# A change to a kernel

A Trainium2 kernel in raw Bass. Each change is traced through the code before it is run; then its result is given, and at the end why.

## The inputs

The reference program's inputs, by name, type and shape:

~~~text
x: float32 [2048, 64]
adj: int32 [2048, 2048]
L0_gnn_W: float32 [64, 64]
L0_gnn_a: float32 [128, 1]
L1_gnn_W: float32 [64, 64]
L1_gnn_a: float32 [128, 1]
L2_gnn_W: float32 [2, 64, 64]
L2_gnn_lin_w: float32 [2, 128, 32]
L2_gnn_lin_b: float32 [2, 32]
L2_gnn_attn: float32 [2, 32, 1]
L2_gnn_mlp_w: float32 [192, 64]
L2_gnn_mlp_b: float32 [64]
L3_gnn_w_k: float32 [64, 8]
L3_gnn_w_q: float32 [64, 8]
~~~

## The kernel

This version passes the check below. Parts that the changes do not touch are left out, as marked.

~~~python
import math
from contextlib import ExitStack
import concourse.bass as bass
from concourse import mybir
P = 128
N = 2048
F = 64
NB = N // P
CH = 1024
NCH = N // CH
CB = CH // P
HB = CB // 2
BANK = 512
U = 4
GAT = 4
# ... lines 16 to 18 left out
WIN = 32
# ... lines 20 to 22 left out
SPAN = WIN * EXPS * 128 * (1 - 2.0 ** -12)
SLOPE = 0.2
FIX = GAT
REACH = 8.1
LEAN = 5.5 * 128
PARTS = 3
KR = PARTS * PARTS * EMB
# ... lines 30 to 32 left out
for _name, _width in (("ident", P), ("center", P), ("pick", 2), ("wt", GAT * 2 * (F + 2)),
                      ("half", 2), ("win", WIN), ("wTt", GAT * P), ("av", GAT * 2), ("lwT", 2 * P), ("atv", 2),
# ... lines 35 to 41 left out
def program(nc, xT_d, cst_d, late_d, adjT_d, out_d):
# ... lines 43 to 46 left out
    with ctx:
        def sb(name, shape, dt=f32):
            return ctx.enter_context(nc.sbuf_tensor(name, shape, dt))
        def ps(name, shape):
            return ctx.enter_context(nc.psum_tensor(name, shape, f32))
        def sem(name):
            return ctx.enter_context(nc.semaphore(name))
# ... lines 54 to 57 left out
        prob = big[:, 0:4 * N].bitcast(f32).rearrange("p (u n) -> p u n", u=U)
# ... lines 59 to 61 left out
        aB = sb("aB", [P, N])
        KQ = wB[:].bitcast(bf16).rearrange("p (c t n) -> p c t n", c=NCH, t=2)
        accf = aB
        row3 = sb("row3", [PARTS, CH], bf16)
# ... lines 66 to 74 left out
        wt = const("wt").rearrange("p (l k) -> p l k", l=GAT)
        wt4 = const("wt").rearrange("p (l h f) -> p l h f", l=GAT, h=2)
        half = const("half")
        mw = const("mw").rearrange("p (t f) -> p t f", t=3)
        wkq, mb, win = const("wkq"), const("mb"), const("win")
        restore = const("restore")
        wTt = const("wTt")[0:F].rearrange("p (l k) -> p l k", l=GAT)
        av = const("av")[0:F].rearrange("p (l t) -> p l t", l=GAT)
        lwT = const("lwT")[0:32].rearrange("p (l k) -> p l k", l=2)
        atv, lbv = const("atv")[0:32], const("lbv")[0:32]
# ... lines 85 to 90 stand in the diff
        mhalf = sb("mhalf", [P, CB])
        lnS = sb("lnS", [P, 1])
        cb = sb("cb", [P, 2])
        x = sb("x", [P, NCH, BANK])
        xq = sb("xq", [P, NCH, BANK])
        hq = sb("hq", [P, NCH, BANK])
        g = sb("g", [P, NCH, BANK])
        h0 = sb("h0", [P, NCH, BANK])
        h1 = sb("h1", [P, NCH, BANK])
        sS = sb("sS", [P, BANK])
# ... lines 101 to 107 left out
        sq = sb("sq", [P, NCH, BANK])
        Wh = [sb(f"Wh{k}", [P, NB, F]) for k in range(2)]
        level = sb("level", [P, NB, WIN], bf16)
        gridz = sb("gridz", [P, NB, WIN])
        code = gridz[:].rearrange("p b w -> p (b w)")
        uv = [sb(f"uv{k}", [P, NB, 2]) for k in range(2)]
        v8 = [sb(f"v8{k}", [P, NB]) for k in range(2)]
        v2 = [sb(f"v2{k}", [P, NB]) for k in range(2)]
        vext = sb("vext", [P, 2])
        rowx = sb("rowx", [2, 1])
        diag2 = sb("diag2", [2, 2])
        rng = sb("rng", [P, 4])
        wsq = sb("wsq", [F, FIX])
        normsq = sb("normsq", [P, FIX])
        norm = sb("norm", [P, FIX])
        bound = sb("bound", [P, FIX])
        step = sb("step", [P, FIX])
# ... lines 125 to 130 stand in the diff
        rr = sb("rr", [P, NB])
        ff = sb("ff", [P, NB])
        ffk = sb("ffk", [P, NB])
        wS = sb("wS", [P, CB])
        r1 = sb("r1", [P, CB])
        r2 = sb("r2", [P, CB])
        w3 = sb("w3", [P, NB, PARTS], bf16)
        kq = sb("kq", [P, CB, 2, EMB])
        kqr = sb("kqr", [P, CB, 2, EMB])
        parts = sb("parts", [P, CB, 2, PARTS, EMB], bf16)
# ... lines 141 to 149 left out
        X = [ps(f"X{k}", [P, CH]) for k in range(2)]
        PROD = [ps(f"PROD{k}", [P, BANK]) for k in range(2)]
        S = ps("S", [P, BANK])
        M = ps("M", [P, BANK])
# ... lines 154 to 163 left out
        consts = sem("consts")
# ... lines 165 to 181 left out
        wrow_ready = sem("wrow_ready")
        wB_psum = sem("wB_psum")
        wB_ready = sem("wB_ready")
# ... lines 185 to 192 left out
        wsquare_ready = sem("wsquare_ready")
        reachsq_ready = sem("reachsq_ready")
        reach_ready = sem("reach_ready")
        wsq_ready = sem("wsq_ready")
        norm_psum = sem("norm_psum")
        normsq_ready = sem("normsq_ready")
        norm_ready = sem("norm_ready")
        top_psum = sem("top_psum")
# ... lines 201 to 206 stand in the diff
        p_free = sem("p_free")
        p_added = sem("p_added")
        prod_done = sem("prod_done")
        s_copied = sem("s_copied")
        p_copied = sem("p_copied")
        sum_psum = sem("sum_psum")
        rec_ready = sem("rec_ready")
        rec_psum = sem("rec_psum")
# ... lines 215 to 246 left out
        zT_psum = sem("zT_psum")
        y_ready = sem("y_ready")
        out_ready = sem("out_ready")
        TURN = [(PROD[0], PROD[1]), (M, PROD[1])]
        LOWER = [(M, S), (M, PROD[1])]
        LAG = 5
        back = [X[0][:, BANK:CH], M[:]]
        ADD_BEHIND = ({3: (1,), 6: (4,), 8: (5,), 12: (10,)}, {3: (1,), 5: (2, 3), 7: (4,)})
# ... lines 255 to 261 stand in the diff
            return ((0, 1, 4, 5, 10), (0, 1, 2, 3, 4))[c_all % NCH]
        def first_sum(c_all):
            return next(k for k in range(1, NB, 2) if k not in added(c_all))
        def added_by(c_all, k):
            return ADDS * (c_all - 1) + max(added(c_all).index(k), 1)
        def kept(c, k):
            return att[c][:, (k + CB) % NB if c == 0 else k, :]
        def blocks(c, hh):
            return slice(CB * c + HB * hh, CB * c + HB * (hh + 1))
# ... lines 271 to 279 stand in the diff
            return (X[1][:, 0:BANK] if n % 2 == 0 else M, EB[n % 2])[hh]
        def slot(n):
            return stage[:, SLOT_OF[n], :] if SLOT_OF[n] < 8 else aB[:, CH:N].bitcast(i32)
        def uses(n):
            return sum(1 for m in range(n + 1) if SLOT_OF[m] == SLOT_OF[n])
        def by_dve(n):
            return n < NB and n % 3 == 0
        def copies_by_dve(n):
# ... lines 288 to 294 left out
        def feat(hh):
            return slice(F * hh, F * (hh + 1))
        def cols(c):
            return slice(c * CH, (c + 1) * CH)
        def half_cols(c, hh):
            return slice(c * CH + hh * BANK, c * CH + (hh + 1) * BANK)
# ... lines 301 to 310 left out
                sp.dma_start(slot(n), adjT_d[b * P:(b + 1) * P, cols(n // NB)]).then_inc(ld_adj[SLOT_OF[n]], 16)
            sp.dma_start(late[:], late_d).then_inc(ld_late, 16)
            for c in range(NCH):
                sp.wait_ge(out_ready, c + 1)
                sp.dma_start(out_d[c], x[:, c, :]).then_inc(st_out, 16)
            sp.wait_ge(st_out, 16 * NCH)
        @block.gpsimd
        def _(pool):
# ... lines 319 to 324 stand in the diff
            pool.memset(Kst[:], 0.0).then_inc(consts, 1)
            pool.wait_ge(consts, N_C)
            n_root = [0]
            def inverse_root(dst, src):
                n_root[0] += 1
                pool.wait_ge(var_ready, n_root[0])
                pool.tensor_tensor(dst, src, mhalf[:], ALU.pow).then_inc(r_ready, 1)
            def below_one(c):
                pool.tensor_scalar(xq[:, c, :], x[:, c, :], -1.0, None, ALU.add).then_inc(xq_ready, 1)
            def mix_terms(c):
                pool.wait_ge(h0_ready, c + 1)
                pool.tensor_scalar(xq[:, c, :], h0[:, c, :], SLOPE, -(1 - SLOPE), ALU.mult, ALU.add).then_inc(xq_ready, 1)
# ... lines 337 to 341 left out
            pool.tensor_tensor(norm[:], normsq[:], mhalf[:, 0:FIX], ALU.pow).then_inc(norm_ready, 1)
# ... lines 343 to 358 left out
        def _(act):
            act.dma_start(cst[:], cst_d).then_inc(ld_c, 16)
            act.wait_ge(consts, N_C)
# ... lines 362 to 364 left out
            def w_row(n):
                act.wait_ge(wrow_psum, n + 1)
                act.activation(row3[:], EB[n % 2][:].bitcast(bf16)[0:PARTS, :], ACT.Copy).then_inc(wrow_ready, 1)
            def w_broadcast(n):
                c = n % 2
                act.wait_ge(wB_psum, n + 1)
                for hh in range(2):
                    act.activation(wB[:, half_cols(c, hh)], row_bank(n, hh)[:], ACT.Copy).then_inc(wB_ready, 1)
# ... lines 373 to 391 stand in the diff
                act.wait_ge(prod_done, NCH * l + c + 1)
                act.activation(pS, PROD[c][:], ACT.Copy).then_inc(p_copied, 1)
            def elu_exp(l, c):
                n = NCH * l + c
                act.wait_ge(om_ready, n + 1)
                if 1 <= n <= 4:
                    act.wait_ge(x_new, n)
                elif 5 <= n <= 6:
                    act.wait_ge(h_ready, n - 4)
                elif n == 7:
                    act.wait_ge(mlp_psum, 1)
                if l < 2:
                    ins = act.activation(eo, om, ACT.Exp)
                else:
                    ins = act.activation(eo, om, ACT.Exp, bias=lnS[:, 0:1])
# ... lines 407 to 422 left out
            def adjacency8(n):
                b, part = n % NB, cols(n // NB)
                act.wait_ge(adj_ready, n + 1)
                act.activation(adj[:, b, part], nadj[:, b, part], ACT.Identity, bias=1.0,
# ... lines 427 to 431 left out
            adjacency8(4)
            adjacency8(5)
            w_row(1)
            w_broadcast(1)
            for n in range(7, NB):
                if not by_dve(n):
                    adjacency8(n)
            for l in range(GAT):
# ... lines 440 to 447 stand in the diff
                    w_row(2 * l + 1)
                for k in range(NB):
                    exponential(l, 0, k)
                    if l == 0 and k % 2 and k < 12:
                        adjacency8(NB + 3 + k)
                        adjacency8(NB + 4 + k)
                    if l == 0 and k == 13:
# ... lines 455 to 460 stand in the diff
                    exponential(l, 1, k)
                    if k == 1:
                        sum_copy(l, 0)
                    if k == 6:
                        elu_exp(l, 0)
                    if k == 11 and l < 2:
                        square(2 * l + 2)
                    if k == 11 and l == 3:
                        square(2 * GAT - 2)
# ... lines 470 to 479 left out
            def stored(c, k):
                s = NB * c + k
                act.wait_ge(s_ready, s + 1)
                act.activation(kept(c, k), X[s % 2][:], ACT.Copy).then_inc(s_stored, 1)
            def lower_row(c):
                act.wait_ge(low_psum, c + 1)
                for b in range(2):
                    act.activation(accf[:, half_cols(c, b)], LOWER[c][b][:], ACT.Copy).then_inc(low_ready, 1)
            def attention(c, k):
                act.wait_ge(s_lowered, NB * c + k + 1)
                act.activation(kept(c, k), kept(c, k), ACT.Exp).then_inc(a_ready, 1)
# ... lines 491 to 495 left out
            def reciprocal_copy(c):
                act.wait_ge(rowrec_psum, c + 1)
                act.activation(recB[c], (M, X[0])[c][:, 0:BANK], ACT.Copy).then_inc(recB_ready, 1)
# ... lines 499 to 505 left out
            square(2 * GAT - 1)
# ... lines 507 to 536 left out
        def _(pe):
            pe.wait_ge(consts, N_C)
# ... lines 539 to 547 left out
            for l in range(GAT):
# ... lines 549 to 552 left out
            def repeat(bank_of, count):
                for _ in range(count):
                    pe.matmul(bank_of[:, 0:BANK], bigI[:], nadj[:, 0, 0:BANK], start=True, stop=True)
            def centre(n):
# ... lines 557 to 559 left out
                elif n % 2 == 0:
# ... lines 561 to 593 left out
            def w_rows(n):
                c = n % 2
                pe.wait_ge(w3_ready, n + 1)
                for b in range(CB):
                    last = pe.transpose(EB[c][:].bitcast(bf16)[0:PARTS, b * P:(b + 1) * P], w3[:, CB * c + b, :], identb[:])
                last.then_inc(wrow_psum, 1)
            def w_broadcast(n):
                c = n % 2
                pe.wait_ge(wrow_ready, n + 1)
                for hh in range(2):
                    last = pe.matmul(row_bank(n, hh)[:], ones3[:], row3[:, hh * BANK:(hh + 1) * BANK], start=True, stop=True)
# ... lines 605 to 610 stand in the diff
                    last = pe.matmul(EB[c][feat(hh), bb * P:(bb + 1) * P], col, ident, start=True, stop=True)
                last.then_inc(rb_psum, 1)
            def reach_row():
                pe.wait_ge(vext_ready, 1)
                pe.wait_ge(p_copied, 5)
                pe.transpose(PROD[0][0:2, 0:P], vext[:], ident).then_inc(vrow_psum, 1)
            def reach_spread():
                pe.wait_ge(diag_ready, 1)
                pe.matmul(PROD[0][:, 0:2], onef2[:], diag2[:], start=True, stop=True).then_inc(range_psum, 1)
            def early_levels(l, lo, hi):
                pe.wait_ge(level_ready, 2 * l)
                pe.wait_ge(wh_ready, 2 * (2 * l + 1))
                for jb in range(lo, hi):
                    for q in range(4):
                        pe.matmul(M[WIN * q:WIN * (q + 1), :], level[:, jb, :],
                                  adj[:, jb, q * BANK:(q + 1) * BANK], start=jb == 0, stop=False)
            def top_levels(l):
                pe.wait_ge(level_ready, 2 * l + 1)
                pe.wait_ge(wB_ready, 2 * (2 * l + 1))
                for jb in range(CB if l else 0, NB):
# ... lines 631 to 633 left out
                    for q in range(4):
                        last = pe.matmul(M[WIN * q:WIN * (q + 1), :], level[:, jb, :],
                                         adj[:, jb, q * BANK:(q + 1) * BANK], start=jb == 0, stop=jb == NB - 1)
                if l:
                    last.then_inc(top_psum, 1)
                if l == 2:
                    root_broadcast(0)
                elif l:
                    repeat(X[0], 4)
# ... lines 643 to 649 stand in the diff
                else:
                    pe.wait_ge(adj8_act, copies_by_act(NB * c + jb))
                for q in range(2 * c, 2 * c + 2):
                    last = pe.matmul(M[WIN * q:WIN * (q + 1), :], level[:, jb, :],
# ... lines 654 to 663 stand in the diff
            def mask(l, c, k):
                t = NB * (NCH * l + c) + k
                pe.wait_ge(x_written, t + 1)
                for hh in range(2):
                    for side in range(2):
                        last = pe.matmul(X[t % 2][feat(side), hh * BANK:(hh + 1) * BANK], bigI[:, feat(side)],
                                         nadj[:, k, half_cols(c, hh)], start=False, stop=True, skip_group_check=True)
                last.then_inc(x_masked, 1)
            def products(l, c, k):
                t = NB * (NCH * l + c) + k
                pe.wait_ge(p_ready, t + 1)
                for hh in range(2):
                    last = pe.matmul(PROD[c][feat(hh), :], Wh[l % 2][:, k, :], prob[:, t % U, hh * BANK:(hh + 1) * BANK],
# ... lines 677 to 681 left out
            def sums(l, c, k):
# ... lines 683 to 690 left out
                for strip in range(4):
                    tile, hh = t - 1 + strip // 2, strip % 2
                    src = acc[c] if tile == t - 1 and k - 1 in added(c_all) else prob[:, tile % U, :]
                    last = pe.matmul(S[32 * strip:32 * strip + 32, :], onesf[:, 0:32],
                                     src[:, hh * BANK:(hh + 1) * BANK], start=k == first_sum(c_all),
# ... lines 696 to 709 left out
            def mlp(c):
# ... lines 711 to 713 left out
                for k, src in enumerate((h0, h1)):
# ... lines 715 to 738 left out
            def key_rows(c):
                pe.wait_ge(kst_ready, c + 1)
                for t, st in enumerate((Kst, Qst)):
# ... lines 742 to 751 left out
            pe.matmul(X[1][:, 0:FIX], onesf[0:F, 0:1].broadcast_to([F, P]), wsq[:], start=True,
# ... lines 753 to 755 left out
            for n in range(NCH):
                w_rows(n)
                w_broadcast(n)
            for l in range(GAT):
                top_levels(l)
                if l:
                    w_rows(2 * l + 1)
                repeat(M, 17 if l else 8)
# ... lines 764 to 770 stand in the diff
                    for p in range(NB // 2):
                        k = 2 * p
                        if p == 0 and l == 2:
                            pe.wait_ge(h0_ready, c + 1)
                        if c and p == NB // 2 - 1:
                            pe.wait_ge(p_ready, NB * (NCH * l + c + 1))
                            sums(l, c, k + 1)
                            products(l, c, k)
# ... lines 779 to 781 left out
                        if l == 0 and c == 0:
                            products(0, 0, k)
                            products(0, 0, k + 1)
                            if p == 6:
                                shift_products(0, 2, 4)
# ... lines 787 to 795 left out
                            continue
                        for i in range(2):
                            products(l, c, k + i)
                            if p < NB // 2 - 1:
                                mask(l, c, k + 2 + i)
                            else:
                                mask(l, 1, i)
                        sums(l, c, k + 1)
# ... lines 804 to 810 stand in the diff
                            total(l, 0)
                        if p == 1:
                            reciprocal_rows(l, 0)
                        if l < 2:
                            if p == 4:
                                centre(2 * l + 2)
                            if p == 5:
                                variances(2 * l + 2)
# ... lines 819 to 837 left out
                if l == 3:
                    repeat(X[0], 2)
# ... lines 840 to 842 left out
                if l < 2:
# ... lines 844 to 851 left out
                    repeat(X[0], 2)
                if l == 2:
# ... lines 854 to 857 left out
                    repeat(X[0], 4)
            def score(s):
# ... lines 860 to 862 left out
                for hh in range(2):
                    pe.matmul(X[s % 2][:, hh * BANK:(hh + 1) * BANK], bigI[:], nadj[:, jb, half_cols(c, hh)],
                              start=True, stop=False)
                for hh in range(2):
                    last = pe.matmul(X[s % 2][:, hh * BANK:(hh + 1) * BANK],
                                     KQ[0:KPAD, jb // CB, 1, (jb % CB) * P:(jb % CB + 1) * P],
                                     KQ[0:KPAD, c, 0, hh * BANK:(hh + 1) * BANK], start=False, stop=True)
# ... lines 870 to 882 left out
            def propagate(out, c, src, jb):
                for hh in range(2):
                    last = pe.matmul(out[feat(hh), :], src[:, jb, :], kept(c, jb)[:, hh * BANK:(hh + 1) * BANK],
# ... lines 886 to 892 left out
            def row_totals(c):
                pe.wait_ge(rowsum_ready, c + 1)
                for bb in range(HB):
                    last = pe.matmul((M, X[0])[c][:, 2 * bb:2 * bb + 2], sT[:, bb * P:(bb + 1) * P],
                                     ident[:, F - 1::F], start=True, stop=True)
                last.then_inc(rowsum_psum, 1)
            def spread_totals(c):
                pe.wait_ge(rowrec_ready, c + 1)
                for b in range(CB):
                    hh, bb = b % 2, b // 2
                    col = rec8[:, b:b + 1].broadcast_to([P, F])
                    last = pe.matmul((M, X[0])[c][feat(hh), bb * P:(bb + 1) * P], col, ident, start=True, stop=True)
                last.then_inc(rowrec_psum, 1)
            def turn(n):
# ... lines 907 to 909 left out
                for bb in range(HB):
                    rows = z[n % 2][:, bb * P:(bb + 1) * P]
                    if n < NCH:
                        last = pe.matmul(back[n % 2][:, bb * P:(bb + 1) * P], rows, restore, start=True, stop=True)
                    else:
                        last = pe.transpose(back[n % 2][:, bb * P:(bb + 1) * P], rows, ident)
# ... lines 916 to 965 left out
            for q in range(1, 4):
                for c in range(NCH):
                    n = NCH * q + c
                    for jb in range(NB):
# ... lines 970 to 977 left out
                        last = propagate(PROD[c] if q % 2 == 0 else X[1][:, c * BANK:(c + 1) * BANK], c, Y[(q + 1) % 2], jb)
# ... lines 979 to 989 left out
        def _(dve):
            steps = [0]
            def link(ins):
                steps[0] += 1
                ins.then_inc(dve_step, 1)
                dve.wait_ge(dve_step, steps[0])
# ... lines 996 to 1000 left out
            def split(src, dst):
                link(dve.tensor_copy(dst[0], src))
                link(dve.tensor_tensor(r1[:], src, dst[0], ALU.subtract))
                link(dve.tensor_copy(dst[1], r1[:]))
                link(dve.tensor_tensor(r2[:], r1[:], dst[1], ALU.subtract))
# ... lines 1006 to 1009 left out
            def variance(n):
                c = n % 2
                dve.wait_ge(var_psum, n + 1)
                dve.tensor_scalar(var[:, CB * c:CB * (c + 1)].rearrange("p (h b) -> p h b", h=2),
                                  sums_of(n)[:, 300:300 + CB].rearrange("p (b h) -> p h b", h=2), 1.0 / F, 1e-5,
                                  ALU.mult, ALU.add).then_inc(var_ready, 1)
# ... lines 1016 to 1019 left out
            def features(n):
# ... lines 1021 to 1025 left out
                for i in range(2):
                    raw = feature_block(n, i)[:, :, :, F:F + 2]
                    if lf < 3:
                        scale = quarter(rr, c, i).unsqueeze(3).broadcast_to([P, 2, 2, 2])
                        link(dve.tensor_tensor(dst[:, :, i, :, :], raw, scale, ALU.mult))
                    else:
                        link(dve.tensor_copy(dst[:, :, i, :, :], raw))
            def feature_rows(n, i):
# ... lines 1034 to 1036 left out
                if lf < 3:
                    scale = quarter(rr, c, i).unsqueeze(3).broadcast_to([P, 2, 2, F])
                    ins = dve.tensor_tensor(dst, raw, scale, ALU.mult)
# ... lines 1040 to 1042 left out
            def row_parts(n):
                lf, c = n // 2, n % 2
                u = uv[lf % 2][:, CB * c:CB * (c + 1), 0]
                if lf < 2:
                    link(dve.tensor_scalar(wS[:], u, -(1 - SLOPE), None, ALU.mult))
                else:
                    link(dve.tensor_scalar(wS[:], u, cb[:, lf - 2:lf - 1], -(1 - SLOPE), ALU.add, ALU.mult))
                signal(split(wS[:], [w3[:, CB * c:CB * (c + 1), k] for k in range(PARTS)]), w3_ready, n + 1)
            def value_levels(l):
                par = l % 2
                v = uv[par][:, :, 1]
# ... lines 1054 to 1059 stand in the diff
                                              istep[:, l:l + 1], win.unsqueeze(1).broadcast_to([P, hi - lo, WIN]),
                                              ALU.mult, ALU.add))
                dve.tensor_scalar(level[:, lo:hi, :].bitcast(i16), gridz[:, lo:hi, :], 0.0, float(TOP), ALU.max,
                                  ALU.min).then_inc(level_ready, 1)
            def reach_maximum():
                dve.wait_ge(wsquare_ready, 1)
                link(dve.tensor_reduce(rowsq[:], g[:].rearrange("p c (b f) -> p (c b) f", f=F), AX.X, ALU.add))
                dve.tensor_reduce(vext[:, 0:1], rowsq[:], AX.X, ALU.max)
                dve.tensor_reduce(vext[:, 1:2], rowsq[:], AX.X, ALU.max).then_inc(vext_ready, 1)
            def reach_diagonal():
                dve.wait_ge(vrow_psum, 1)
                link(dve.tensor_reduce(rowx[:], PROD[0][0:2, 0:P], AX.X, ALU.max))
                dve.tensor_scalar(diag2[:], ident[0:2, 0:2], rowx[:], None, ALU.mult).then_inc(diag_ready, 1)
            def reach_square():
                dve.wait_ge(range_psum, 1)
                dve.tensor_scalar(rng[:, 0:1], PROD[0][:, 0:1], 1e-30, None, ALU.max).then_inc(reachsq_ready, 1)
            def reach_bound():
                dve.wait_ge(reach_ready, 1)
                link(dve.tensor_tensor(reach[:], reach[:], rng[:, 0:1], ALU.mult))
                link(dve.tensor_scalar(reach[:], reach[:], (1 - SLOPE) * 1.001 / REACH, SLOPE, ALU.mult, ALU.add))
                link(dve.tensor_scalar(bound[:, 3:4], bound[:, 3:4], reach[:], None, ALU.mult))
                link(dve.tensor_scalar(step[:, 3:4], bound[:, 3:4], 2.0 / SPAN, None, ALU.mult))
                link(dve.reciprocal(istep[:, 3:4], step[:, 3:4]))
# ... lines 1083 to 1088 stand in the diff
                dve.tensor_tensor(wsq[:], dst, dst, ALU.mult).then_inc(wsq_ready, 1)
            def weight_norms():
                dve.wait_ge(norm_psum, 1)
                dve.tensor_scalar(normsq[:], X[1][:, 0:FIX], 1e-30, None, ALU.max).then_inc(normsq_ready, 1)
            def value_bounds():
                dve.wait_ge(norm_ready, 1)
                link(dve.tensor_tensor(bound[:], norm[:], normsq[:], ALU.mult))
                link(dve.tensor_scalar(bound[:], bound[:], REACH, None, ALU.mult))
                link(dve.tensor_scalar(step[:], bound[:], 2.0 / SPAN, None, ALU.mult))
                link(dve.reciprocal(istep[:], step[:]))
# ... lines 1099 to 1104 stand in the diff
                                  ALU.min).then_inc(code_ready, 1)
            def low_rows(l, c, hh):
# ... lines 1107 to 1124 stand in the diff
                c_all = NCH * l + c
                t = NB * c_all + k
                dve.wait_ge(p_ready, t + 1)
                if k == 1:
                    ins = dve.tensor_tensor(acc[c], prob[:, (t - 1) % U, :], prob[:, t % U, :], ALU.add)
                else:
                    dve.wait_ge(p_added, added_by(c_all, k) - 1)
                    ins = dve.tensor_tensor(acc[c], acc[c], prob[:, t % U, :], ALU.add)
# ... lines 1133 to 1137 left out
            def falling(l, c):
# ... lines 1139 to 1141 left out
                dve.scalar_tensor_tensor(om, pS, 0.0, EA[c][:], ALU.min, ALU.mult).then_inc(om_ready, 1)
            def rising(l, c):
                dve.wait_ge(rec_psum, NCH * l + c + 1)
                dve.wait_ge(p_copied, NCH * l + c + 1)
                signal(dve.scalar_tensor_tensor(rp, pS, 0.0, EA[c][:], ALU.max, ALU.mult), rp_ready, NCH * l + c + 1)
            def shifted(l, c):
                n = NCH * l + c
                s = 1.0 if l < 2 else 1 - SLOPE
                dve.wait_ge(xq_ready, min(n, 4 + c) + 1)
                signal(dve.scalar_tensor_tensor(tb, rp, s, xq[:, c, :], ALU.mult, ALU.add), t_ready, n + 1)
            def activated(l, c):
                n = NCH * l + c
                dve.wait_ge(e_ready, n + 1)
                ins = dve.tensor_tensor((x, x, h1)[l][:, c, :], tb, eo, ALU.add)
                if l < 2:
                    signal(ins, x_new, n + 1)
                else:
                    signal(ins, h_ready, n - 3)
            def input_rows(c):
                dve.wait_ge(rb_psum, c + 1)
                signal(dve.tensor_tensor(h0[:, c, :], g[:, c, :], EB[c][:], ALU.mult), h0_ready, c + 1)
            def mlp_rows(c):
                dve.wait_ge(ld_late, 16)
                dve.wait_ge(mlp_psum, c + 1)
                ins = dve.scalar_tensor_tensor(x[:, c, :], EB[c][:], mb, x[:, c, :], ALU.add, ALU.add)
                signal(ins, x_new, 2 * 2 + c + 1)
            def norms(c):
                dve.wait_ge(kq_psum, c + 1)
                dve.wait_ge(r_ready, 7 + 2 * c)
                b = slice(CB * c, CB * (c + 1))
                link(dve.tensor_tensor(var[:, b].rearrange("p (h b) -> p h b", h=2),
                                       EB[c][:, 0:CB].rearrange("p (b h) -> p h b", h=2),
                                       rr[:, b].rearrange("p (h b) -> p h b", h=2), ALU.mult))
                link(dve.tensor_tensor(var[:, b], var[:, b], rr[:, b], ALU.mult))
                dve.tensor_scalar(var[:, b], var[:, b], 1e-24, None, ALU.max).then_inc(var_ready, 1)
            def keys_scaled(c):
                dve.wait_ge(r_ready, 8 + 2 * c)
                b = slice(CB * c, CB * (c + 1))
                link(dve.tensor_tensor(ff[:, b], ff[:, b], rr[:, b], ALU.mult))
                link(dve.tensor_scalar(ffk[:, b], ff[:, b], 1.0 / math.sqrt(EMB), None, ALU.mult))
# ... lines 1182 to 1185 left out
                dve.tensor_tensor(new[:, :, :, 0, :], raw[:, :, :, 0:EMB], spread(ffk), ALU.mult)
                link(dve.tensor_tensor(new[:, :, :, 1, :], raw[:, :, :, EMB:], spread(ff), ALU.mult))
            def keys_split(c):
                link(dve.tensor_copy(parts[:, :, :, 0, :], kq[:]))
                link(dve.tensor_tensor(kqr[:], kq[:], parts[:, :, :, 0, :], ALU.subtract))
                link(dve.tensor_copy(parts[:, :, :, 1, :], kqr[:]))
                link(dve.tensor_tensor(kqr[:], kqr[:], parts[:, :, :, 1, :], ALU.subtract))
                link(dve.tensor_copy(parts[:, :, :, 2, :], kqr[:]))
                if c:
                    dve.wait_ge(kT_psum, c)
                Ks = Kst[:, :, 0:KR].rearrange("p n (a r) -> p n a r", a=PARTS)
                Qs = Qst[:, :, 0:KR].rearrange("p n (a b e) -> p n a b e", a=PARTS, b=PARTS)
                for t in range(PARTS):
# ... lines 1199 to 1201 left out
            def first_rows(c):
                dve.wait_ge(y0_psum, c + 1)
                b = slice(CB * c, CB * (c + 1))
# ... lines 1205 to 1208 left out
                dve.tensor_tensor(new, old, scale, ALU.mult).then_inc(y0_ready, 1)
            dve.wait_ge(consts, N_C)
            dve.wait_ge(ld_c, 16)
            dve.tensor_copy(identb[:], ident).then_inc(dve_const, 1)
            dve.tensor_scalar(bigI[:], ident, BIG, None, ALU.mult).then_inc(dve_const, 1)
# ... lines 1214 to 1217 left out
            for hh in range(2):
                dve.tensor_copy(wt4[feat(hh), :, hh, F:F + 2],
                                M[feat(hh), 16:16 + 2 * GAT].rearrange("p (l t) -> p l t", l=GAT)).then_inc(prep_ready, 1)
            weight_squares()
            dve.memset(Qst[:], 0.0).then_inc(dve_const, 1)
            def mask_words(n):
                dve.wait_ge(ld_adj[SLOT_OF[n]], 16 * uses(n))
                dve.tensor_scalar(nadj[:, n % NB, cols(n // NB)], slot(n), 0, -1.0, ALU.is_gt, ALU.add).then_inc(adj_ready, 1)
# ... lines 1226 to 1250 left out
            for l in range(GAT):
# ... lines 1252 to 1258 left out
                    if l < 3:
                        shifted(l - 1, 1)
                if l == 0:
                    for n in range(NB - 1, NB + 2):
                        mask_words(n)
                top_codes(l + 2 if l else 1, slice(0, P if l else P // 2))
                if l == 0:
                    for n in range(NB + 2, NB + 4):
# ... lines 1267 to 1279 stand in the diff
                        if k <= 10:
                            for n in range(NB + (5 if k > 1 else 4) + k, NB + 6 + (k if k else -1)):
                                mask_words(n)
                        if k == 13:
                            top_codes(2, slice(P // 2, P))
                        if k == NB - 1:
                            for hh in range(2):
                                target_first(0, 1, hh)
                                target_second(0, 1, hh)
                        continue
                    for i in ADD_BEHIND[0].get(k, ()):
# ... lines 1291 to 1298 stand in the diff
                    exponents(l, 1, k)
                    for i in ADD_BEHIND[1].get(k, ()):
                        accumulate(l, 1, i)
                    if k == 4:
                        reciprocals(l, 0)
                    if k == 5:
                        falling(l, 0)
                    if k == 6:
                        rising(l, 0)
                    if l == 2:
                        if k == 1:
                            reach_maximum()
                        if k == 8:
                            reach_diagonal()
                        if k == 11:
                            reach_square()
                        if k == 14:
# ... lines 1316 to 1321 stand in the diff
                    if l < 2:
                        if k == 13:
                            clip(2 * l + 2)
                        if k == 15:
                            variance(2 * l + 2)
                    if l == 3:
                        if k == 11:
                            mlp_rows(0)
# ... lines 1330 to 1349 left out
                if l == 2:
                    activated(l, 1)
# ... lines 1352 to 1356 left out
            def maxima(c, k):
                s = NB * c + k
                dve.wait_ge(s_stored, s + 1)
                if k:
                    ins = dve.tensor_tensor(accf[:, cols(c)], accf[:, cols(c)], kept(c, k), ALU.max)
# ... lines 1362 to 1364 left out
            def column_max(c):
                dve.wait_ge(maxT_psum, c + 1)
                for b in range(2):
                    ins = dve.tensor_reduce(vm[:, HB * b:HB * (b + 1)], TURN[c][b][:].rearrange("p (b n) -> p b n", b=HB),
                                            AX.X, ALU.max)
                link(ins)
                signal(dve.tensor_scalar(vm[:], vm[:], -1.0, None, ALU.mult), vm_ready, c + 1)
            def lowered(c, k):
                dve.wait_ge(low_ready, 2 * (c + 1))
                dve.tensor_tensor(kept(c, k), kept(c, k), accf[:, cols(c)], ALU.add).then_inc(s_lowered, 1)
            def row_reciprocals(c):
# ... lines 1376 to 1378 left out
                dve.reciprocal(rec8[:], (M, X[0])[c][:, 0:CB]).then_inc(rowrec_ready, 1)
            def scaled(n):
# ... lines 1381 to 1387 left out
                src = PROD[c][:] if q % 2 == 0 else X[1][:, c * BANK:(c + 1) * BANK]
                ins = dve.tensor_tensor(z[n % 2], src, recB[c], ALU.mult)
                signal(ins, z_ready, n + 1)
                if q % 2:
                    coef = (0.5, 1.0 / 6.0)[q // 2]
                    ins = dve.scalar_tensor_tensor(x[:, c, :], z[n % 2], coef, x[:, c, :], ALU.mult, ALU.add)
                    if q == 3:
                        ins.then_inc(out_ready, 1)
                    else:
                        link(ins)
            def restored(c):
                dve.wait_ge(restored_psum, c + 1)
                signal(dve.tensor_tensor(x[:, c, :], x[:, c, :], S[:], ALU.add), x_restored, c + 1)
# ... lines 1401 to 1424 left out
            for k in range(NB):
# ... lines 1426 to 1428 left out
                if k == 12:
                    scaled(0)
            restored(0)
            row_reciprocals(1)
            for n in range(1, 4 * NCH):
                scaled(n)
                if n == 1:
                    restored(1)
def kernel(**inputs):
# ... lines 1438 to 1444 left out
    def put(name, value, rows=slice(None)):
        to, table = (late, LATE) if name in LATE else (cst, CONST)
        at, width = table[name]
        to[rows, at:at + width] = value
# ... lines 1449 to 1454 left out
    for hh in range(2):
        rows = slice(F * hh, F * (hh + 1))
        wide = np.zeros((F, GAT, 2, F + 2), dtype=np.float32)
        wide[:, :, hh, 0:F] = w.transpose(1, 0, 2)
        put("wt", wide.reshape(F, -1), rows)
        both = np.zeros((F, 3, 2, F), dtype=np.float32)
        both[:, :, hh, :] = a["L2_gnn_mlp_w"].reshape(3, F, F).transpose(1, 0, 2)
        put("mw", both.reshape(F, -1), rows)
        pair = np.zeros((F, 2, 2 * EMB), dtype=np.float32)
        pair[:, hh, :] = np.concatenate([a["L3_gnn_w_k"], a["L3_gnn_w_q"]], axis=1)
        put("wkq", pair.reshape(F, -1), rows)
        put("half", np.arange(2) == hh, rows)
        put("mb", a["L2_gnn_mlp_b"].reshape(F, 1), rows)
    restore = np.eye(P)
    for hh in range(2):
# ... lines 1470 to 1472 left out
    put("win", LOW + SPAN / 2 - np.arange(WIN) * (EXPS * 128))
    wT = w.transpose(2, 0, 1)
    put("wTt", np.concatenate([wT, wT], axis=2).reshape(F, -1), slice(0, F))
    av = np.zeros((F, GAT, 2), dtype=np.float32)
    for l, name in enumerate(("L0_gnn_a", "L1_gnn_a")):
        av[:, l, :] = a[name].reshape(2, F).T
    put("av", av.reshape(F, -1), slice(0, F))
    put("lwT", a["L2_gnn_lin_w"].transpose(2, 0, 1).reshape(32, -1), slice(0, 32))
    put("atv", a["L2_gnn_attn"][:, :, 0].T, slice(0, 32))
    put("lbv", a["L2_gnn_lin_b"].T, slice(0, 32))
    arrays = {
        "xT": a["x"].reshape(NCH, 2, BANK, F).transpose(0, 1, 3, 2).reshape(NCH, P, BANK),
# ... lines 1485 to 1492 left out
    out = nc.dram_tensor("out", (NCH, P, BANK), mybir.dt.float32, kind="ExternalOutput").ap()
# ... lines 1494 to 1496 left out
    return outT.reshape(NCH, 2, F, BANK).transpose(0, 1, 3, 2).reshape(N, F)
~~~

## The check

Each version is built for the chip and then run in the instruction-level simulator with its race detector on. The run must end, and the outputs must be finite and agree with the reference within bounds. A version can fail by a data race, a semaphore race, a deadlock, NaN or inf, wrong values, a read of memory that it has not written, or a refusal by the build. The simulator fills memory that was never written with NaN and refuses most reads of bytes that still belong to an earlier tile.

## Change 1, to the kernel above

~~~diff
--- before.py
+++ after.py
@@ -85,6 +85,9 @@
         identb = sb("identb", [P, P], bf16)
         bigI = sb("bigI", [P, P], bf16)
         ones3 = sb("ones3", [PARTS, P], bf16)
+        minus3 = sb("minus3", [PARTS, P], bf16)
+        cFull = sb("cFull", [P, P])
+        cLow = sb("cLow", [P, P])
         onesf = sb("onesf", [P, F])
         onef2 = sb("onef2", [2, P])
         c16 = sb("c16", [P, P])
@@ -125,6 +128,9 @@
         istep = sb("istep", [P, FIX])
         nvs = sb("nvs", [P, GAT])
         nvb = sb("nvb", [P, GAT])
+        nvb8 = sb("nvb8", [P, GAT])
+        nvb2 = sb("nvb2", [P, GAT])
+        v2f = sb("v2f", [P, NB])
         rowsq = sb("rowsq", [P, NB])
         reach = sb("reach", [P, 1])
         var = sb("var", [P, NB])
@@ -201,6 +207,9 @@
         code_ready = sem("code_ready")
         nv_psum = sem("nv_psum")
         nv_ready = sem("nv_ready")
+        c_scaled = sem("c_scaled")
+        first_psum = sem("first_psum")
+        v2f_ready = sem("v2f_ready")
         x_written = sem("x_written")
         x_masked = sem("x_masked")
         p_ready = sem("p_ready")
@@ -255,7 +264,7 @@
         ADDS = 4
         SLOT_OF = [n % SLOTS for n in range(NB)] + [(7, 8, 4, 5, 6)[j % 5] for j in range(NB)]
         block = ctx.enter_context(nc.Block())
-        N_C = 7
+        N_C = 8
         def added(c_all):
             if c_all == 0:
                 return ()
@@ -271,9 +280,11 @@
         def bank(c, hh):
             return (EA, EB)[hh][c]
         def shift_bank(l, q):
-            if l == 0 and q >= 2:
+            if q >= 2:
                 return (PROD[1], M)[q - 2][:]
-            return X[q // 2][:, (q % 2) * BANK:(q % 2 + 1) * BANK]
+            return X[0][:, q * BANK:(q + 1) * BANK]
+        def shift_count(l, q):
+            return q + 1 if l == 0 else 2 * l + q + 1
         def row_bank(n, hh):
             if n < NCH:
                 return bank(n % 2, hh)
@@ -319,6 +330,7 @@
             pool.memset(onesf[:], 1.0).then_inc(consts, 1)
             pool.memset(mhalf[:], -0.5).then_inc(consts, 1)
             pool.memset(ones3[:], 1.0).then_inc(consts, 1)
+            pool.memset(minus3[:], -1.0).then_inc(consts, 1)
             pool.memset(onef2[:], 1.0).then_inc(consts, 1)
             pool.memset(c16[:], 2.0 ** -16).then_inc(consts, 1)
             pool.memset(lnS[:], math.log(1 - SLOPE)).then_inc(consts, 1)
@@ -373,19 +385,21 @@
             def shift_rows(l, lo, hi):
                 act.wait_ge(nv_param, 1 + l // 3)
                 for q in range(lo, hi):
-                    act.wait_ge(nv_psum, 4 * l + q + 1)
+                    act.wait_ge(nv_psum, shift_count(l, q))
                     act.activation(aB[:, q * BANK:(q + 1) * BANK], shift_bank(l, q),
                                    ACT.Identity, bias=nvb[:, l:l + 1], scale=nvs[:, l:l + 1]).then_inc(nv_ready, 1)
             def exponential(l, c, k):
                 t = NB * (NCH * l + c) + k
                 act.wait_ge(x_masked, t + 1)
+                if l and t % (NCH * NB) == 0:
+                    act.wait_ge(v2f_ready, l)
                 if t >= U:
                     act.wait_ge(p_free, (t - U) // 2 + 1)
                     if (t - U) % NB in added((t - U) // NB):
                         act.wait_ge(p_added, added_by((t - U) // NB, (t - U) % NB))
                     if (t - U) % NB >= NB - 2:
                         act.wait_ge(prod_done, (t - U) // NB + 1)
-                act.activation(prob[:, t % U, :], X[t % 2][:], ACT.Exp, bias=v2[l % 2][:, k:k + 1]).then_inc(p_ready, 1)
+                act.activation(prob[:, t % U, :], X[t % 2][:], ACT.Exp, bias=(v2f if l and c == 0 else v2[l % 2])[:, k:k + 1]).then_inc(p_ready, 1)
             def sum_copy(l, c):
                 act.wait_ge(p_free, (NCH * l + c + 1) * NB // 2)
                 act.activation(sS[:], S[:], ACT.Copy).then_inc(s_copied, 1)
@@ -440,8 +454,8 @@
                 if l == 0:
                     adjacency8(NB)
                     adjacency8(NB + 1)
-                shift_rows(l, 0, 4 if l else 2)
                 if l == 0:
+                    shift_rows(0, 0, 2)
                     adjacency8(NB + 2)
                     adjacency8(NB + 3)
                 if l:
@@ -455,6 +469,8 @@
                         shift_rows(0, 2, 4)
                     if k == 3 and l:
                         w_broadcast(2 * l + 1)
+                    if k == 5 and l:
+                        shift_rows(l, 2, 4)
                     if k == 14 and l == 2:
                         feature_squares()
                 for k in range(NB):
@@ -605,6 +621,8 @@
                 last.then_inc(wB_psum, 1)
             def root_broadcast(c):
                 pe.wait_ge(wB_ready, 2 * (4 + c + 1))
+                if c:
+                    pe.wait_ge(nv_ready, shift_count(2, 2))
                 for b in range(CB):
                     hh, bb = b // HB, b % HB
                     col = rr[:, CB * c + b:CB * c + b + 1].broadcast_to([P, F])
@@ -643,7 +661,10 @@
                 else:
                     for hh in range(2):
                         repeat(X[1][:, hh * BANK:(hh + 1) * BANK], 1)
-                shift_products(l, 0, 4 if l else 2)
+                if l:
+                    first_targets(l)
+                else:
+                    shift_products(0, 0, 2)
             def chunk_levels(c, jb):
                 if by_dve(NB * c + jb):
                     pe.wait_ge(adj8_dve, copies_by_dve(NB * c + jb))
@@ -654,10 +675,24 @@
                                      adj[:, jb, q * BANK:(q + 1) * BANK], start=jb == 0, stop=jb == NB - 1)
                 if jb == NB - 1:
                     last.then_inc(top_psum, 1)
+            def first_targets(l):
+                pe.wait_ge(wrow_ready, 2 * l + 1)
+                for hh in range(2):
+                    pe.matmul(X[1][:, hh * BANK:(hh + 1) * BANK], minus3[:], row3[:, hh * BANK:(hh + 1) * BANK],
+                              start=True, stop=False)
+                pe.wait_ge(c_scaled, l)
+                pe.wait_ge(code_ready, l + 2)
+                for t, scaled in enumerate((cFull, cLow)):
+                    for hh in range(2):
+                        rows = slice(WIN * hh, WIN * (hh + 1))
+                        last = pe.matmul(X[t][:, hh * BANK:(hh + 1) * BANK], scaled[rows, :], code[rows, :],
+                                         start=t == 0, stop=True)
+                        if t:
+                            last.then_inc(first_psum, 1)
             def shift_products(l, lo, hi):
                 pe.wait_ge(code_ready, l + 2 if l or lo else 1)
                 if lo:
-                    pe.wait_ge(wB_ready, 4)
+                    pe.wait_ge(wB_ready, 4 * (l + 1))
                 for q in range(lo, hi):
                     rows = slice(WIN * q, WIN * (q + 1))
                     pe.matmul(shift_bank(l, q), c16[rows, :], code[rows, :], start=True, stop=True).then_inc(nv_psum, 1)
@@ -764,7 +799,8 @@
                 if l == 0:
                     chunk_levels(1, 0)
                     chunk_levels(1, 1)
-                pe.wait_ge(nv_ready, 4 * (l + 1) if l else 2)
+                if l == 0:
+                    pe.wait_ge(nv_ready, 2)
                 mask(l, 0, 0)
                 mask(l, 0, 1)
                 for c in range(NCH):
@@ -804,7 +840,9 @@
                         if c == 0:
                             if p == 0 and l:
                                 w_broadcast(2 * l + 1)
-                            if p == 2 and l == 2:
+                            if p == 2:
+                                shift_products(l, 2, 4)
+                            if p == 3 and l == 2:
                                 root_broadcast(1)
                             continue
                         if p == 0:
@@ -1054,6 +1092,8 @@
                 block_levels(l, CB if l else 0, NB)
                 dve.tensor_scalar(v8[par][:], v, 1 - SLOPE, None, ALU.mult)
                 dve.tensor_scalar(v2[par][:], v, SLOPE, None, ALU.mult)
+                if l:
+                    dve.tensor_scalar(v2f[:], v, SLOPE, nvb2[:, l:l + 1], ALU.mult, ALU.add).then_inc(v2f_ready, 1)
             def block_levels(l, lo, hi):
                 v = uv[l % 2][:, lo:hi, 1]
                 link(dve.scalar_tensor_tensor(gridz[:, lo:hi, :], v.unsqueeze(2).broadcast_to([P, hi - lo, WIN]),
@@ -1083,6 +1123,15 @@
                 dve.tensor_scalar(nvs[:, 3:4], step[:, 3:4], -1.0, None, ALU.mult)
                 signal(dve.scalar_tensor_tensor(nvb[:, 3:4], step[:, 3:4], float(LOW * WIN + LEAN), bound[:, 3:4],
                                                 ALU.mult, ALU.add), nv_param, 2)
+                offset_parts(slice(3, 4))
+            def offset_parts(part):
+                dve.tensor_scalar(nvb8[:, part], nvb[:, part], 1 - SLOPE, None, ALU.mult)
+                link(dve.tensor_scalar(nvb2[:, part], nvb[:, part], SLOPE, None, ALU.mult))
+            def scaled_ones(l):
+                if l > 1:
+                    dve.wait_ge(first_psum, 2 * (l - 1))
+                dve.tensor_scalar(cFull[:], c16[:], nvs[:, l:l + 1], None, ALU.mult)
+                dve.tensor_scalar(cLow[:], c16[:], nvs[:, l:l + 1], SLOPE, ALU.mult, ALU.mult).then_inc(c_scaled, 1)
             def weight_squares():
                 dve.wait_ge(prep_ready, 3)
                 dst = wt4[0:F, 0:FIX, 0, F + 1:F + 2].rearrange("p l t -> p (l t)")
@@ -1099,6 +1148,7 @@
                 dve.tensor_scalar(nvs[:, 0:FIX], step[:], -1.0, None, ALU.mult)
                 signal(dve.scalar_tensor_tensor(nvb[:, 0:FIX], step[:], float(LOW * WIN + LEAN), bound[:], ALU.mult,
                                                 ALU.add), nv_param, 1)
+                offset_parts(slice(0, FIX))
             def top_codes(n, rows):
                 dve.wait_ge(top_psum, n)
                 dve.tensor_scalar(code[rows, :], M[rows, :].bitcast(i32), float(LOW * 2 ** 16), float(TOP * 2 ** 16), ALU.max,
@@ -1107,18 +1157,23 @@
                 return sq[:, hh, :] if l == 0 and c == 0 else tbuf[:, hh * BANK:(hh + 1) * BANK]
             def target_first(l, c, hh):
                 b = half_cols(c, hh)
-                dve.wait_ge(nv_ready, 4 * l + 2 * c + hh + 1)
+                dve.wait_ge(nv_ready, shift_count(l, 2 * c + hh))
                 dve.wait_ge(wB_ready, 2 * (2 * l + c) + hh + 1)
                 link(dve.scalar_tensor_tensor(low_rows(l, c, hh), aB[:, b], SLOPE, wB[:, b], ALU.mult, ALU.subtract))
             def target_second(l, c, hh):
                 b = half_cols(c, hh)
                 link(dve.tensor_tensor(aB[:, b], aB[:, b], low_rows(l, c, hh), ALU.min))
+            def first_rows_of(l, hh):
+                b = half_cols(0, hh)
+                dve.wait_ge(first_psum, 2 * (l - 1) + hh + 1)
+                link(dve.scalar_tensor_tensor(aB[:, b], X[0][:, hh * BANK:(hh + 1) * BANK], nvb8[:, l:l + 1],
+                                              X[1][:, hh * BANK:(hh + 1) * BANK], ALU.add, ALU.min))
             def exponents(l, c, k):
                 t = NB * (NCH * l + c) + k
+                if k == 0 and c == 0 and l:
+                    dve.wait_ge(wB_ready, 4 * l + 2)
                 if k >= 2 or c:
                     dve.wait_ge(p_ready, t - 1)
-                elif k == 1:
-                    dve.wait_ge(nv_ready, 4 * (l + 1) if l else 2)
                 dve.scalar_tensor_tensor(X[t % 2][:], wB[:, cols(c)], v8[l % 2][:, k:k + 1], aB[:, cols(c)], ALU.max,
                                          ALU.add).then_inc(x_written, 1)
             def accumulate(l, c, k):
@@ -1267,13 +1322,14 @@
                         mask_words(n)
                 if l == 2:
                     input_rows(0)
-                if l == 1:
-                    activated(l - 1, 1)
                 if l:
                     row_parts(2 * l + 1)
                 for hh in range(2):
-                    target_first(l, 0, hh)
-                    target_second(l, 0, hh)
+                    if l:
+                        first_rows_of(l, hh)
+                    else:
+                        target_first(l, 0, hh)
+                        target_second(l, 0, hh)
                 for k in range(NB):
                     exponents(l, 0, k)
                     if l == 0:
@@ -1291,8 +1347,8 @@
                         accumulate(l, 0, i)
                     if k in (5, 9, 11, 13):
                         (target_second if k in (9, 13) else target_first)(l, 1, k // 10)
-                    if k == 1 and l == 2:
-                        activated(1, 1)
+                    if k == 1 and l in (1, 2):
+                        activated(l - 1, 1)
                     if k == 11 and l == 2:
                         input_rows(1)
                 for k in range(NB):
@@ -1316,6 +1372,8 @@
                             reach_bound()
                     if k == 7:
                         shifted(l, 0)
+                    if l < 3 and k == 15:
+                        scaled_ones(l + 1)
                     if l < 3:
                         if k == 8:
                             activated(l, 0)
~~~

### Trace

1. Hunks in order.
 - SBUF: `minus3`, `cFull`, `cLow`, `nvb8`, `nvb2`, `v2f` added.
 - Semaphores: `c_scaled`, `first_psum`, `v2f_ready` added. `N_C` goes 7 to 8.
 - `shift_bank`: q 0 and 1 use X[0]; q 2 and 3 use PROD[1] and M for every layer. `shift_count` numbers `nv_psum` and `nv_ready`.
 - Pool: one more memset on `consts`.
 - ACT: `shift_rows` waits by `shift_count`; `exponential` waits `v2f_ready` and takes `v2f` as bias; `shift_rows(l, 2, 4)` moves to k == 5 for l > 0.
 - PE: `root_broadcast(1)` waits `nv_ready` and moves to p == 3; `first_targets` replaces the shift products of q 0 and 1 for l > 0; `shift_products(l, 2, 4)` goes at p == 2; the `nv_ready` wait before the masks stays only for l == 0.
 - DVE: `v2f`, `offset_parts`, `scaled_ones`, `first_rows_of`; `exponents` gets a `wB_ready` wait and loses an `nv_ready` wait; `activated(0, 1)` moves to k == 1.

2. Constants. The eighth Pool memset increments `consts` once, so N_C = 8 agrees. `minus3` is bf16 [3, 128], and `row3` is bf16 [3, 1024]. The product over three partitions is a legal matmul and gives minus the row in each 512-column bank.

3. Does the algebra hold? The old target is min(A, SLOPE*A - w), with A = nvs*s + nvb. X[0] gets nvs*s and X[1] gets SLOPE*nvs*s - w. `first_rows_of` forms min(X0 + 0.8*nvb, X1), which is the old target minus 0.2*nvb. `v2f` adds SLOPE*nvb in the exponent's bias. For c == 1 the old path runs and `v2` is used. The values agree.

4. Accumulation flags in `first_targets`. X[1] is opened by `minus3` with start=True, stop=False; the `cLow` product has `start=t == 0`, so False for t = 1. X[0] is opened by `cFull` with True. Each half is its own 2 KiB bank, so by the Trainium skill's PSUM page no clear by one group reaches the other. `code[rows, :]` for hh 0 and 1 takes rows 0-31 and 32-63, as q 0 and 1 did.

5. Operands of `scaled_ones`. It runs at k == 15 of chunk 1 for l = 0, 1, 2 and makes the matrices of 1, 2, 3. `reach_bound` at k == 14 of l == 2 has finished column 3 of `nvs` before that. `c_scaled` reaches l before `first_targets(l)` proceeds. For l > 1 the wait `first_psum >= 2 * (l - 1)` holds the overwrite until both `cLow` products of the previous layer are complete, and the `cFull` products precede those on PE, whose matmuls complete in program order. No hazard is found there.

6. Could `row3` be overwritten under `first_targets`? ACT's `w_row(2l+1)` needs w_rows(2l+1) on PE, which PE issues after `top_levels(l)`, hence after `first_targets(l)`. The completing transpose carries `wrow_psum`, so the reads are over. This closes.

7. Counts of `nv_psum` and `nv_ready`. Layer 0 adds 4. Layer 1 adds two: q 2 is count 5 and q 3 is count 6. `shift_count(1, 2)` = 2 + 2 + 1 = 5 and `shift_count(1, 3)` = 6. Layers 2 and 3 give 7, 8 and 9, 10. The numbers are consistent; when each one arrives is a separate matter.

8. Layer 1, chunk 0, on PE, by hand. The masks of tiles 0 and 1 come first. Then each pair p runs `products(l, c, k + i)` followed by `mask(l, c, k + 2 + i)`:
 - p = 0 masks 2 and 3, then issues `w_broadcast(3)`.
 - p = 1 masks 4 and 5.
 - p = 2 has k = 4 and masks 6 and 7, then `sums(l, c, 5)`, and only then `shift_products(l, 2, 4)`.
 The `continue` for chunk 0 of layer 0 does not apply here.

9. What does the mask of tile 6 need? With l = 1, c = 0, t = 16 * 2 + 6 = 38, and `pe.wait_ge(x_written, t + 1)` asks for 39. `x_written` is incremented only by `exponents`: 32 times in layer 0, then once per tile. Value 39 is the increment of `exponents(1, 0, 6)`.

10. Does DVE reach `exponents(1, 0, 6)`? At k = 5 it issues `exponents(l, 0, 5)`, which brings the count to 38. The entry for 5 in `ADD_BEHIND[0]` is absent. The next statement is `if k in (5, 9, 11, 13)`, and for 5 the selected call is `target_first(l, 1, 0)`. Its first wait is `dve.wait_ge(nv_ready, shift_count(l, 2 * c + hh))`, that is `nv_ready >= 5`. This stands before the next trip of the loop, so before `exponents(1, 0, 6)`.

11. Who raises `nv_ready` to 5? Only `shift_rows` increments it. Layer 0 leaves 4. In layer 1 the only call is ACT's `shift_rows(l, 2, 4)` after `exponential(l, 0, 5)`. Its loop begins with `act.wait_ge(nv_psum, shift_count(l, q))`, so `nv_psum >= 5`. `nv_psum` is incremented only by `shift_products`, since `first_targets` increments `first_psum`. The fifth increment belongs to `shift_products(1, 2, 4)`, which PE places behind masks 6 and 7.

12. The chain closes on itself. PE waits at the mask of tile 6 for `x_written` 39. DVE waits at k = 5 for `nv_ready` 5. ACT, after the exponential of tile 5, waits for `nv_psum` 5. PE would supply that only after the mask. Could another path break it? The old code had all four `shift_rows` of the layer before the exponentials, so `nv_ready` was already satisfied at k = 5; that arrangement is gone. Layer 0 is unaffected: its loop does `continue` before `target_first`, and its chunk-1 targets come at k == 15 with products at p == 6. Each queue's waits are in program order, and none of the three can be passed. The cycle does not depend on timing.

13. Remaining places. `shift_products(l, 2, 4)` writes M after `wB_ready >= 4 * (l + 1)`, so the broadcast row in M has been copied. PROD[1] was read by `sum_copy(l - 1, 1)`, whose ACT call site is left out. `root_broadcast(1)` at p == 3 waits `nv_ready` 7, which guards the copy of q 2 if EB[1] is PROD[1]; the definition of EB is left out. `first_targets` writes X[1] before its wait on `code_ready`; whether a feature read of X[1] can still be pending depends on lines 631-633 and on the bank of `feature_block`, both left out. The later `activated(0, 1)` still gives `x_new` 2 at k = 1, ahead of `elu_exp(1, 0)` in chunk 1; other readers of x are left out.

14. Weighing. The algebra, flags and counts close, and the unseen bank questions are only possible faults. The cycle of step 12 is certain on every schedule, at layer 1, tile 6, before any output is stored. The forecast is that the run stops with PE, DVE and ACT waiting on each other.

Verdict before the run: it deadlocks (chance of passing: 4 in 100).

### Result

The version was refused by the build.

~~~text
AssertionError: scalar_tensor_tensor: in0 and in1 cannot both be in PSUM; an instruction reads at most one non-scalar input from PSUM (copy one to SBUF first)
  line 1552, in kernel: program(nc, *aps, out)
  line 1027, in program: @block.vector
  line 1329, in _: first_rows_of(l, hh)
  line 1169, in first_rows_of: link(dve.scalar_tensor_tensor(aB[:, b], X[0][:, hh * BANK:(hh + 1) * BANK], nvb8[:, l:l + 1],
~~~

## Trying a fix

The build refuses a `scalar_tensor_tensor` whose in0 and in1 are both in PSUM. Line 1329 calls `first_rows_of`, whose call at line 1169, added by the change, passes halves of `X[0]` and `X[1]`; `nvb8` is a pointer scalar and does not count. One tensor input must come from SBUF. `aB[:, b]`, the destination, can hold `X[0] + nvb8` before the minimum, with no new buffer. The refusal hid the cycle of steps 8 to 12: DVE waits at k = 5 for `nv_ready` 5, ACT for `nv_psum` 5, PE at mask 6 for `x_written` 39. The products must precede mask 6, but follow `w_broadcast(2 * l + 1)` at p = 0, because both use M. The end of p = 1 satisfies both.

~~~diff
--- before.py
+++ after.py
@@ -841,5 +841,5 @@
                             if p == 0 and l:
                                 w_broadcast(2 * l + 1)
-                            if p == 2:
+                            if p == 1:
                                 shift_products(l, 2, 4)
                             if p == 3 and l == 2:
@@ -1167,6 +1167,6 @@
                 b = half_cols(0, hh)
                 dve.wait_ge(first_psum, 2 * (l - 1) + hh + 1)
-                link(dve.scalar_tensor_tensor(aB[:, b], X[0][:, hh * BANK:(hh + 1) * BANK], nvb8[:, l:l + 1],
-                                              X[1][:, hh * BANK:(hh + 1) * BANK], ALU.add, ALU.min))
+                link(dve.tensor_scalar(aB[:, b], X[0][:, hh * BANK:(hh + 1) * BANK], nvb8[:, l:l + 1], None, ALU.add))
+                link(dve.tensor_tensor(aB[:, b], aB[:, b], X[1][:, hh * BANK:(hh + 1) * BANK], ALU.min))
             def exponents(l, c, k):
                 t = NB * (NCH * l + c) + k
~~~

Each instruction now has one PSUM tensor, and `link` orders the two over `aB`. At the end of p = 1 masks 4 and 5 are issued, so ACT can pass exponentials 3 and 5, copy the broadcast, then raise `nv_ready` to 5 and 6; DVE goes on to tile 6. `steps` counts the extra link itself. The risk left is a pending reader of `X[1]` or `PROD[1]` in left-out lines, which the refusal would have hidden. Passing is somewhat more likely than not. Chance of passing: 66 in 100.

The patched version failed with a data race.

~~~text
PsumBankConflict: PSUM bank conflict (core 0): PE WRITE(X1) and the earlier PE WRITE(X1) both use PSUM bank 3, partitions 0-31, and nothing orders them: the earlier instruction is PE instruction #501 and engine PE is only synchronized with PE instructions through #495. PSUM collision: two Tensor Engine matmuls from different row tiles (stationary operands at SBUF partitions 0 and 32, tiling mode 32x128) write the same PSUM bank quadrant (partitions 0-127 and 0-127) without ordering. The PE array runs different row tiles of one tiling mode concurrently; on trn2 this is NRT error 1004 (PSUM_COLLISION) at 4 or more fp32 columns per matmul and silently wrong sums at 1-2 columns. Order the two with a semaphore wait, or put them on different banks. (neuron-cc's scheduler fences such pairs, in a pass concourse does not run; Tile serializes the accesses to each PSUM bank.)
[cut]
~~~

### A second try, on top of the first

The first try got past the refusal; a race that it hid now shows, and the run does not yet prove the end of the cycle. PE's writes to `X1` in bank 3, with stationary operands at SBUF partitions 0 and 32, are unordered; PE is synchronized only through #495, the earlier is #501. In `first_targets`, `minus3[:]` starts at partition 0, but for hh = 1 `scaled[rows, :]` starts at WIN = 32. With t = 1 both write `X[1]`'s second half. The waits between follow DVE work that does not depend on the `minus3` product. The output is cut. The repair needs PE to wait for that product's completion, because the sum must stay in one bank. `cFull` shares no bank with `minus3`; the later products wait for `wB_ready`, after the `ones3` writes.

~~~diff
--- before.py
+++ after.py
@@ -211,4 +211,5 @@
         first_psum = sem("first_psum")
         v2f_ready = sem("v2f_ready")
+        minus_psum = sem("minus_psum")
         x_written = sem("x_written")
         x_masked = sem("x_masked")
@@ -679,6 +680,8 @@
                 pe.wait_ge(wrow_ready, 2 * l + 1)
                 for hh in range(2):
-                    pe.matmul(X[1][:, hh * BANK:(hh + 1) * BANK], minus3[:], row3[:, hh * BANK:(hh + 1) * BANK],
-                              start=True, stop=False)
+                    last = pe.matmul(X[1][:, hh * BANK:(hh + 1) * BANK], minus3[:], row3[:, hh * BANK:(hh + 1) * BANK],
+                                     start=True, stop=False)
+                last.then_inc(minus_psum, 1)
+                pe.wait_ge(minus_psum, l)
                 pe.wait_ge(c_scaled, l)
                 pe.wait_ge(code_ready, l + 2)
~~~

`minus_psum` rises once for each of layers 1, 2 and 3, on the second `minus3` product, so the wait for l is exact and cannot block: its own queue issued that product earlier. Both `minus3` writes are then complete before any `cLow` write. One more semaphore is the only resource. Left-out lines may still hide a reader of `X[1]` or a clash over `PROD[1]`, so the odds stay moderately above even. Chance of passing: 72 in 100.

The patched version passed the check.

The run confirms that the four hunks of the two tries together pass; no run tested the moved `shift_products` alone, and the patched version was not run on a chip. The patch cures the two faults that the messages report. It gives up one fused DVE instruction per half and lets PE wait for `minus3` to complete. The first try's "The products must precede mask 6" holds only with `target_first` at k = 5; a call after `exponents(l, 0, 7)` would also open the cycle, since PE issues masks 6 and 7 before the products at p = 2.

## Why change 1 failed

The Trainium skill's PSUM page allows a VectorE instruction at most one tensor input from PSUM; pointer scalars do not count. The call is built when l is 1, whatever the semaphores would do. In the original kernel `target_first` and `target_second` took the shift values from `aB` in SBUF, into which ACT had copied the shift banks.

The race falls under another rule of that page: different row tiles may not write one PSUM bank at the same time, and software must keep them apart. Before the change, each shift bank took a single product of its layer, so no sum joined two row tiles.

On a chip. The build refuses this version, so no program exists and nothing reaches a chip.

The trace in hindsight. Step 3 worked out "`first_rows_of` forms min(X0 + 0.8*nvb, X1)" as algebra and never asked in which memory X0 and X1 lie. The printed `ps(f"X{k}", [P, CH])` and the one-input limit would have shown the refusal, which comes before any wait can matter.

The cycle of steps 8 to 12 holds on recount, but the forecast of a deadlock named a fault that the build never let run. The cycle was neither shown nor refuted by a run.

Step 4 checked the flags, the clearing of bits and the rows of `code`, but not the row tiles. `minus3` has rows 0-2, while `cLow` for hh = 1 has rows 32-63, a different row tile on the same bank of `X[1]`. The first try's run showed that race, and in the patched version the wait on `minus_psum` orders the two.

To carry over. When a change gives a VectorE instruction a tensor input in PSUM, look up where each tensor input is allocated and allow at most one in PSUM, before tracing any semaphore. When several matmuls write one bank quadrant, summed or not, compare the start partitions of their stationary operands as well, and order those of different row tiles of one tiling mode with a semaphore wait or an explicit drain, or put them on different banks.
